# Image-major token rows in DRAM, two-column slot indices, filler matmuls, and a reordered expert pipeline

A Trainium2 kernel in raw Bass, reviewed for correctness before it was run.

## The reference

~~~python
import numpy as np
import jax
import jax.numpy as jnp
def _softmax(x, axis=-1):
    return jax.nn.softmax(x, axis=axis)
def _gelu(x):
    return jax.nn.gelu(x, approximate=True)
def _silu(x):
    return jax.nn.silu(x)
def _sigmoid(x):
    return jax.nn.sigmoid(x)
def _layernorm(x, axis=-1, eps=1e-05):
    m = jnp.mean(x, axis=axis, keepdims=True)
    v = jnp.var(x, axis=axis, keepdims=True)
    return (x - m) / jnp.sqrt(v + eps)
def _scatter_add(tgt, idx, src, axis=0):
    return tgt.at[idx].add(src)
def _segment_sum(src, seg, n):
    return jax.ops.segment_sum(src, seg, n)
kernel_name = 'mk_metaformer_d1_conv_nchw512_r4_dc0041'
def setup_inputs(seed: int=0):
    np.random.seed(seed)
    _w = jnp.asarray
    def _rec_inputs():
        import jax
        import jax.numpy as jnp
        _gk = jax.random.key(seed)
        x = -0.0002091 + 1 * jax.random.normal(jax.random.fold_in(_gk, 1), (16, 128, 28, 28), jnp.float32)
        return x
    x = _rec_inputs()
    def _L0_conv_setup():
        import jax, jax.numpy as jnp
        import numpy as np
        from jax import lax
        EPS = 1e-05
        DW_THRESH = 4.0
        PW_THRESH = 0.001
        C_IN = 128
        C_OUT = 128
        def _bn(x, g, b, m, v):
            inv = g * lax.rsqrt(v + EPS)
            return x * inv[None, :, None, None] + (b - m * inv)[None, :, None, None]
        def _prune(x, thresh):
            amax = jnp.max(jnp.abs(x), axis=(2, 3), keepdims=True)
            return jnp.where(amax < thresh, jnp.zeros_like(x), x)
        key = jax.random.key(seed)
        ks = jax.random.split(key, 8)
        B, H, W = (16, 28, 28)
        x = jax.random.normal(ks[0], (B, C_IN, H, W), dtype=jnp.float32)
        dw_w = jax.random.normal(ks[1], (C_IN, 1, 3, 3), dtype=jnp.float32) * 0.1
        dw_b = jax.random.normal(ks[2], (C_IN,), dtype=jnp.float32) * 0.1
        bn1_g = jnp.ones((C_IN,), jnp.float32)
        bn1_b = jnp.zeros((C_IN,), jnp.float32)
        bn1_m = jnp.zeros((C_IN,), jnp.float32)
        bn1_v = jnp.ones((C_IN,), jnp.float32)
        pw_w = jax.random.normal(ks[3], (C_OUT, C_IN, 1, 1), dtype=jnp.float32) * 0.05
        pw_b = jax.random.normal(ks[4], (C_OUT,), dtype=jnp.float32) * 0.1
        bn2_g = jnp.ones((C_OUT,), jnp.float32)
        bn2_b = jnp.zeros((C_OUT,), jnp.float32)
        bn2_m = jnp.zeros((C_OUT,), jnp.float32)
        bn2_v = jnp.ones((C_OUT,), jnp.float32)
        return dict(x=x, dw_w=dw_w, dw_b=dw_b, bn1_g=bn1_g, bn1_b=bn1_b, bn1_m=bn1_m, bn1_v=bn1_v, pw_w=pw_w, pw_b=pw_b, bn2_g=bn2_g, bn2_b=bn2_b, bn2_m=bn2_m, bn2_v=bn2_v)
    _L0_conv_all = _L0_conv_setup()
    _L0_conv_in = {k: v for k, v in _L0_conv_all.items() if k in ('dw_w', 'dw_b', 'bn1_g', 'bn1_b', 'bn1_m', 'bn1_v', 'pw_w', 'pw_b', 'bn2_g', 'bn2_b', 'bn2_m', 'bn2_v')}
    del _L0_conv_all
    def _L0_ffn_setup():
        import jax, jax.numpy as jnp
        import numpy as np
        B, T, D = (4, 2048, 128)
        E, F, CAP = (8, 512, 1024)
        key = jax.random.key(seed)
        ks = jax.random.split(key, 6)
        s = 0.02
        return {'x': jax.random.normal(ks[0], (B, T, D), dtype=jnp.float32), 'Wr': jax.random.normal(ks[1], (D, E), dtype=jnp.float32) * s, 'W1': jax.random.normal(ks[2], (E, D, F), dtype=jnp.float32) * s, 'b1': jax.random.normal(ks[3], (E, F), dtype=jnp.float32) * s, 'W2': jax.random.normal(ks[4], (E, F, D), dtype=jnp.float32) * s, 'b2': jax.random.normal(ks[5], (E, D), dtype=jnp.float32) * s}
    _L0_ffn_all = _L0_ffn_setup()
    _L0_ffn_in = {k: v for k, v in _L0_ffn_all.items() if k in ('Wr', 'W1', 'b1', 'W2', 'b2')}
    del _L0_ffn_all
    return {'x': x, 'L0_conv_dw_w': _L0_conv_in['dw_w'], 'L0_conv_dw_b': _L0_conv_in['dw_b'], 'L0_conv_bn1_g': _L0_conv_in['bn1_g'], 'L0_conv_bn1_b': _L0_conv_in['bn1_b'], 'L0_conv_bn1_m': _L0_conv_in['bn1_m'], 'L0_conv_bn1_v': _L0_conv_in['bn1_v'], 'L0_conv_pw_w': _L0_conv_in['pw_w'], 'L0_conv_pw_b': _L0_conv_in['pw_b'], 'L0_conv_bn2_g': _L0_conv_in['bn2_g'], 'L0_conv_bn2_b': _L0_conv_in['bn2_b'], 'L0_conv_bn2_m': _L0_conv_in['bn2_m'], 'L0_conv_bn2_v': _L0_conv_in['bn2_v'], 'L0_ffn_Wr': _L0_ffn_in['Wr'], 'L0_ffn_W1': _L0_ffn_in['W1'], 'L0_ffn_b1': _L0_ffn_in['b1'], 'L0_ffn_W2': _L0_ffn_in['W2'], 'L0_ffn_b2': _L0_ffn_in['b2']}
def reference(x, L0_conv_dw_w, L0_conv_dw_b, L0_conv_bn1_g, L0_conv_bn1_b, L0_conv_bn1_m, L0_conv_bn1_v, L0_conv_pw_w, L0_conv_pw_b, L0_conv_bn2_g, L0_conv_bn2_b, L0_conv_bn2_m, L0_conv_bn2_v, L0_ffn_Wr, L0_ffn_W1, L0_ffn_b1, L0_ffn_W2, L0_ffn_b2):
    import jax
    import jax.numpy as jnp
    def _L0_conv_ref(x, dw_w, dw_b, bn1_g, bn1_b, bn1_m, bn1_v, pw_w, pw_b, bn2_g, bn2_b, bn2_m, bn2_v):
        import jax, jax.numpy as jnp
        import numpy as np
        from jax import lax
        EPS = 1e-05
        DW_THRESH = 4.0
        PW_THRESH = 0.001
        C_IN = 128
        C_OUT = 128
        def _bn(x, g, b, m, v):
            inv = g * lax.rsqrt(v + EPS)
            return x * inv[None, :, None, None] + (b - m * inv)[None, :, None, None]
        def _prune(x, thresh):
            amax = jnp.max(jnp.abs(x), axis=(2, 3), keepdims=True)
            return jnp.where(amax < thresh, jnp.zeros_like(x), x)
        dn = ('NCHW', 'OIHW', 'NCHW')
        h = lax.conv_general_dilated(x, dw_w, window_strides=(1, 1), padding=((1, 1), (1, 1)), feature_group_count=C_IN, dimension_numbers=dn)
        h = h + dw_b[None, :, None, None]
        h = jax.nn.relu(_bn(h, bn1_g, bn1_b, bn1_m, bn1_v))
        h = _prune(h, DW_THRESH)
        h = lax.conv_general_dilated(h, pw_w, window_strides=(1, 1), padding=((0, 0), (0, 0)), dimension_numbers=dn)
        h = h + pw_b[None, :, None, None]
        h = jax.nn.relu(_bn(h, bn2_g, bn2_b, bn2_m, bn2_v))
        h = _prune(h, PW_THRESH)
        return h
    def _L0_ffn_ref(x, Wr, W1, b1, W2, b2):
        import jax, jax.numpy as jnp
        import numpy as np
        B, T, D = (4, 2048, 128)
        E, F, CAP = (8, 512, 1024)
        Bb, Tt, Dd = x.shape
        N = Bb * Tt
        C = min(CAP, N)
        x_flat = x.reshape(N, Dd)
        logits = x_flat @ Wr
        probs = jax.nn.softmax(logits, axis=0)
        vals, idx = jax.lax.top_k(probs.T, C)
        selected = x_flat[idx]
        h = jax.nn.gelu(jnp.einsum('ecd,edf->ecf', selected, W1) + b1[:, None, :], approximate=False)
        out_e = jnp.einsum('ecf,efd->ecd', h, W2) + b2[:, None, :]
        weighted = vals[..., None] * out_e
        output = jnp.zeros_like(x_flat).at[idx.reshape(-1)].add(weighted.reshape(-1, Dd))
        return output.reshape(Bb, Tt, Dd)
    def _gn(v, G=32, eps=1e-05):
        B_, C_, H_, W_ = v.shape
        g = v.reshape(B_, G, C_ // G, H_, W_)
        m = jnp.mean(g, axis=(2, 3, 4), keepdims=True)
        s = jnp.var(g, axis=(2, 3, 4), keepdims=True)
        return ((g - m) / jnp.sqrt(s + eps)).reshape(v.shape)
    def _ln_c(v, eps=1e-06):
        m = jnp.mean(v, axis=1, keepdims=True)
        s = jnp.var(v, axis=1, keepdims=True)
        return (v - m) / jnp.sqrt(s + eps)
    def _ln_t(v, eps=1e-05):
        m = jnp.mean(v, axis=-1, keepdims=True)
        s = jnp.var(v, axis=-1, keepdims=True)
        return (v - m) / jnp.sqrt(s + eps)
    def _to_tokens(v):
        B_, C_, H_, W_ = v.shape
        return v.reshape(B_, C_, H_ * W_).transpose(0, 2, 1)
    def _from_tokens(t, like):
        B_, C_, H_, W_ = like.shape
        return t.transpose(0, 2, 1).reshape(B_, C_, H_, W_)
    x = x + _L0_conv_ref(_ln_c(x), L0_conv_dw_w, L0_conv_dw_b, L0_conv_bn1_g, L0_conv_bn1_b, L0_conv_bn1_m, L0_conv_bn1_v, L0_conv_pw_w, L0_conv_pw_b, L0_conv_bn2_g, L0_conv_bn2_b, L0_conv_bn2_m, L0_conv_bn2_v)
    t = _to_tokens(x)
    t = t + _L0_ffn_ref(_ln_t(t), L0_ffn_Wr, L0_ffn_W1, L0_ffn_b1, L0_ffn_W2, L0_ffn_b2)
    x = _from_tokens(t, x)
    return x
_drawn_inputs = setup_inputs
def setup_inputs(seed=0):
    import zlib
    import numpy as np
    out = dict(_drawn_inputs(seed))
    spreads = {'L0_conv_bn1_g': (1.0, 0.2),
     'L0_conv_bn1_b': (0.0, 0.1),
     'L0_conv_bn1_m': (0.0, 0.1),
     'L0_conv_bn1_v': (1.0, 0.2),
     'L0_conv_bn2_g': (1.0, 0.6),
     'L0_conv_bn2_b': (0.0, 0.1),
     'L0_conv_bn2_m': (0.0, 0.1),
     'L0_conv_bn2_v': (1.0, 0.6)}
    factors = {'L0_ffn_Wr': 64.0,
     'L0_ffn_W1': 64.0,
     'L0_ffn_b1': 64.0,
     'L0_ffn_W2': 64.0,
     'L0_ffn_b2': 64.0}
    for name, (base, spread) in spreads.items():
        noise = np.random.default_rng([zlib.crc32(name.encode()), seed]).standard_normal(out[name].shape)
        drawn = base * np.exp(spread * noise) if base else spread * noise
        out[name] = jnp.asarray(drawn.astype(out[name].dtype))
    for name, factor in factors.items():
        out[name] = (out[name] * factor).astype(out[name].dtype)
    return out
~~~

## The kernel before

This version passed the check below.

Parts that the change does not touch are left out, as marked.

~~~python
from contextlib import ExitStack
import concourse.bass as bass
from concourse import mybir
ALU = mybir.AluOpType
ACT = mybir.ActivationFunctionType
AX_X = mybir.AxisListType.X
F32 = mybir.dt.float32
F16 = mybir.dt.float16
I32 = mybir.dt.int32
U32 = mybir.dt.uint32
ds = bass.ds
B, C, H, W = 16, 128, 28, 28
HW = H * W
P = 112
TPI = HW // P
TILES = B * TPI
N = B * HW
E, F, CAP = 8, 512, 1024
SB = CAP // 128
FT = F // 128
ROW = C + E + 2
INV, SHIFT = C + E, C + E + 1
HALF = HW // 2
LINES = H // 2
PW = W + 2
HS = CAP // 2
HC = C // 2
LOWER = (LINES + 2) * PW
DW_THRESH, PW_THRESH = 4.0, 0.001
BN_EPS, LN_C_EPS, LN_T_EPS = 1e-5, 1e-6, 1e-5
BANK_TILES = (range(4), range(4, TPI))
PE_TAPS = 6
TAPS = [(dy, dx) for dy in range(3) for dx in range(3)]
DVE_TAPS = len(TAPS) - PE_TAPS
LOOP_FIRST, LOOP_END, LAST_PAIR = 4, B // 2 - 1, B // 2 + 1
LAST, LAST_BUT_ONE = B - 1, B - 2
ROUNDS = 16
OFFSET = HW / 2
LIMIT = float(CAP - B * OFFSET)
UNROLL = 5
BUFS = 4
ENDS = 4
SECOND = E // 2
FOLD_SPOTS = (range(0, 4), range(4, 10), range(10, B))
STORED_BY_SP = 8
LAST_TILES = (TPI - 1) * B
HALVES = ((0, 4), (4, 8))
FIRST_PIECES = ((0, 1), (1, 4), (4, 8))
def pieces(e):
    return FIRST_PIECES if e == 0 else HALVES
def pieces_before(e):
    return sum(len(pieces(k)) for k in range(e))
def found(e, half):
# ... lines 54 to 67 left out
def image(pair, u, lag):
# ... lines 69 to 71 left out
    return active, img, o % 2, use
def since(number, first):
    return not isinstance(number, int) or number >= first
def build(nc, x, dw_w, dw_b, bn1_g, bn1_b, bn1_m, bn1_v, pw_w, pw_b, bn2_g, bn2_b, bn2_m, bn2_v,
# ... lines 76 to 80 left out
    with ExitStack() as ctx:
        def sb(name, shape, dt=F32):
            return ctx.enter_context(nc.sbuf_tensor(name, shape, dt))
        def sem(name):
            return ctx.enter_context(nc.semaphore(name))
        def pair_of(name):
            return [sem(f"{name}{q}") for q in range(2)]
        rows_dram = nc.dram_tensor("token_rows", (N, ROW), F32).ap()
        y_dram = nc.dram_tensor("moe_sum", (N, C), F32).ap()
        late_dram = nc.dram_tensor("moe_sum_late", (N, C), F32).ap()
        late_t = late_dram.rearrange("(p i t) c -> p i t c", p=P, t=TPI)
        rows_t = rows_dram.rearrange("(p i t) c -> p i t c", p=P, t=TPI)
        y_t = y_dram.rearrange("(p i t) c -> p i t c", p=P, t=TPI)
        psA, psB, psC, psD = (ctx.enter_context(nc.psum_tensor(f"ps{n}", [128, 2, 512], F32)) for n in "ABCD")
        ident = sb("ident", [128, 128])
        ones = sb("ones", [128, 128])
        avg = sb("avg", [128, 128])
        before = sb("before", [P, P], F16)
        same_expert = sb("same_expert", [128, 128])
        mod_i = sb("mod_i", [128, 128], I32)
        tile_row = sb("tile_row", [P, P])
        part_i = sb("part_i", [P, 3], I32)
# ... lines 103 to 159 left out
        neg_max = sb("neg_max", [128, E])
        logits_T = sb("logits_T", [P, E * P])
        s_lt = sb("s_lt", [P, P])
        s_eq = sb("s_eq", [P, P])
        s_run = sb("s_run", [P, 2, P], F16)
        s_tie = sb("s_tie", [P, P])
        top = sb("top", [128, E])
        s_edge = sb("s_edge", [P, 2])
        need = sb("need", [P, 1], I32)
        s_abs = sb("s_abs", [P, P + 1], F16)
        s_from = sb("s_from", [P, CAP], F16)
        s_to = sb("s_to", [P, CAP], F16)
        s_in = sb("s_in", [P, CAP], F16)
        s_cmp = sb("s_cmp", [128, SB, P])
        s_p = sb("s_p", [128, SB])
        slot_idx = sb("slot_idx", [128, E, SB], U32)
        w1 = sb("w1", [128, 2, F])
        w2 = sb("w2", [128, 2, FT * C])
        picked = sb("picked", [128, 2, SB, ROW])
# ... lines 179 to 433 left out
        def _(act):
# ... lines 435 to 446 left out
            def step(pair, u):
# ... lines 448 to 482 left out
                if isinstance(img1, int) and img1 == 0:
                    act.wait_ge(s_wps, 1)
                    nc.scalar.activation(pw_T[:, :], psD[:, 0, 0:128], ACT.Copy)
                    nc.scalar.activation(b1_T[:, :], psD[:, 0, 128:128 + E * FT], ACT.Copy).then_inc(s_wsb, 1)
                if on1:
                    if isinstance(img1, int) and img1 == 0:
# ... lines 489 to 496 left out
                if on3:
                    if since(img3, 2):
                        act.wait_ge(s_x1, img3 - 1)
                    for h in range(2):
                        act.wait_ge(s_pw, img3 * 2 + h + 1)
                        nc.scalar.activation(act2[:, q3, h * HALF:(h + 1) * HALF], psB[:, h, 0:HALF], ACT.Relu,
                                             bias=fold[:, 9:10], scale=fold[:, 5:6]).then_inc(s_h2, 1)
                    if since(img3, 1):
                        act.wait_ge(s_kp2, img3)
                    act.wait_ge(s_sg1, img3 + 1)
                    act.wait_ge(s_h2, img3 * 2 + 2)
                    nc.scalar.activation(signs[:, :], act2[:, q3, :], ACT.Sign, bias=limits[:, 1:2],
                                         accum_out=keep2[:, 0:1]).then_inc(s_sg2, 1)
# ... lines 510 to 555 left out
            count_signs(ROUNDS - 1, True)
            def take_turned(e, h):
                act.wait_ge(s_pt, e * 2 + h + 1)
                nc.scalar.activation(picked_T[:, h * HS:(h + 1) * HS], psA[:, h, :], ACT.Copy).then_inc(s_ptc, 1)
            def gate_exps(e):
                for h in range(2):
                    act.wait_ge(s_gat[h][e % BUFS], e // BUFS * (8 * SB) + 8 * SB)
# ... lines 563 to 567 left out
            def last_gate_exps(h):
# ... lines 569 to 573 left out
                nc.scalar.activation(gate_e[:, 4 * h:4 * h + 4],
                                     picked_in[e % BUFS][:, 4 * h:4 * h + 4, C + e:C + e + 1].rearrange("s b a -> s (b a)"),
                                     ACT.Exp, bias=neg_max[:, ds(e, 1)]).then_inc(s_ge, 1)
            def load_gelu(k=0):
                nc.scalar.activation(warm[:, k:k + 1], eps_c[:, :], ACT.Gelu)
            def gelus(e, h, some=range(FT)):
                for f in some:
                    act.wait_ge(s_l1, e * (2 * FT) + (h * FT + f + 1))
                    act.sem_inc(s_act, 1)
                    nc.scalar.activation(hid[:, f, h * HS:(h + 1) * HS], hidden_bank[f], ACT.Gelu,
                                         bias=b1_T[:, ds(e * FT + f, 1)]).then_inc(s_gelu, 1)
            def expert(e):
                if e == 0:
                    take_turned(e, 0)
                    gelus(e, 0, range(2))
                    gate_exps(e)
                    load_gelu()
                    gelus(e, 0, range(2, FT))
                    take_turned(e, 1)
                    gelus(e, 1)
                elif e == E - 1:
                    last_gate_exps(0)
                    load_gelu()
                    gelus(e, 0)
                    last_gate_exps(1)
                    load_gelu(1)
                    take_turned(e, 1)
                    gelus(e, 1)
                else:
                    for h in range(2):
                        gelus(e, h)
                if e == E - 2:
                    take_turned(e + 1, 0)
                elif e < E - 2:
                    for h in range(2):
                        take_turned(e + 1, h)
                    gate_exps(e + 1)
                    load_gelu()
            load_gelu()
            act.wait_ge(s_lz, 16 * B)
            for e in range(E):
                expert(e)
            for b in range(SB):
                act.wait_ge(s_blk[b], 16)
                act.sem_inc(s_landed, 1)
            for img in range(STORED_BY_SP, B):
                act.wait_ge(s_fa, img + 1)
                act.dma_start(out_d[:, ds(img, 1), :], o_img[img % ENDS]).then_inc(s_fo[img % ENDS], 16)
        @block.tensor
        def _(pe):
            pe.wait_ge(s_ident, 1)
            def turn_weights():
# ... lines 626 to 628 left out
                nc.tensor.transpose(psD[:, 0, 128:128 + E * FT], b1_raw[:, :], ident[0:E * FT, 0:E * FT])
                nc.tensor.matmul(psD[:, 0, 384:384 + E], avg[:, :], wr_raw[:, :], start=True, stop=True).then_inc(s_wps, 1)
            def conv_taps(img, q, use):
                pe.wait_ge(s_pad, img * 2 + 2)
# ... lines 633 to 648 left out
            def step(pair, u):
# ... lines 650 to 653 left out
                if on:
                    if since(img, 1):
                        pe.wait_ge(s_pad, img * 2)
                    if since(img, 3):
                        pe.wait_ge(s_h2, img * 2 - 4)
                    for a, tiles in enumerate(BANK_TILES):
                        pe.wait_ge(s_n1, img * 2 + a + 1)
# ... lines 661 to 666 left out
                if on:
                    pe.wait_ge(s_wm, img + 1)
                    if since(img, 1):
                        pe.wait_ge(s_h2, img * 2)
                    for h in range(2):
                        if padded:
                            pe.wait_ge(s_pad, img * 2 + 5 + h)
                        nc.tensor.matmul(psB[:, h, 0:HALF], pw_masked[:, q, :], act1[:, q, h * HALF:(h + 1) * HALF],
                                         start=True, stop=True).then_inc(s_pw, 1)
                on, img, q, use = image(pair, u, 0)
                if on:
# ... lines 678 to 710 left out
            pe.wait_ge(s_lg, 1)
            pe.wait_ge(s_h2, 2 * B)
            by_tile = logits[:, :].rearrange("p (t k) -> p t k", t=TPI)
            for t in range(TPI):
                ins = nc.tensor.transpose(psA[:, t // 4, (t % 4) * P:(t % 4 + 1) * P], by_tile[:, t, :], ident[0:P, 0:P])
            ins.then_inc(s_sp, 1)
            pe.wait_ge(s_sd, 1)
            nc.tensor.transpose(psB[0:1, 0, 0:128], bmax[:, 0:1], ident[:, :]).then_inc(s_sp, 1)
            pe.wait_ge(s_sd, 2)
            nc.tensor.transpose(psB[:, 0, 128:129], mrow[:, 2, :], ident[0:1, 0:1]).then_inc(s_sp, 1)
            pe.wait_ge(s_n3, B)
            by_expert = logits[:, :].rearrange("p (k e) -> p e k", e=E)
# ... lines 723 to 730 left out
            def totals(r):
                pe.wait_ge(s_sgn, r + 1)
                nc.tensor.matmul(psA[:, 0, 0:4], half_same[:, :], sign_sum[:, :], start=True, stop=False)
                pe.wait_ge(s_cnt, r + 1)
                nc.tensor.matmul(psA[:, 0, 0:4], same16[:, :], cnt[:, :], start=False, stop=True).then_inc(s_tot, 1)
            with pe.Fori(0, (ROUNDS - 1) // UNROLL) as turn:
                for k in range(UNROLL):
                    totals(turn * UNROLL + k)
            pe.wait_ge(s_se, 1)
            nc.tensor.matmul(psB[:, 1, 0:1], same_expert[:, :], zsum[:, :], start=True, stop=True).then_inc(s_sp, 1)
            totals(ROUNDS - 1)
            pe.wait_ge(s_sd, 6)
            spread(3, tcol[:, 3:4])
            spread(0, tcol[:, 0:1])
            spread(1, tcol[:, 1:2]).then_inc(s_sp, 1)
            def ties(e):
                pe.wait_ge(s_pm, slot_steps(e) + 3)
                nc.tensor.matmul(psD[0:P, 0, 120:122], before[:, :], s_run[:, :, P - 1], start=True, stop=True).then_inc(s_tie1, 1)
            def slot_ranks(e):
                for number, (lo, hi) in enumerate(pieces(e)):
                    pe.wait_ge(s_own, pieces_before(e) + number + 1)
                    for b in range(lo, hi):
                        to = psA[:, 1, 0:P + 1] if (e, b) == (0, 0) else psD[:, b // 4, (b % 4) * 128:(b % 4) * 128 + P + 1]
                        ins = nc.tensor.matmul(to, s_in[:, b * 128:(b + 1) * 128], s_abs[:, :], start=True, stop=True)
                    ins.then_inc(s_g, 1)
            def turn_picked(e, h):
                if e == 1:
                    pe.wait_ge(s_yb, 1)
                pe.wait_ge(s_pn, e * 2 + h + 1)
                for b in range(4):
                    ins = nc.tensor.transpose(psA[:, h, b * 128:(b + 1) * 128], picked_in[e % BUFS][:, h * 4 + b, 0:C], ident[:, :])
                ins.then_inc(s_pt, 1)
            pe.wait_ge(s_ltc, 2)
            for e in range(2):
                if e:
                    pe.wait_ge(s_idx, pieces_before(e))
                ties(e)
                slot_ranks(e)
            def hidden(e, q, h, after, some=range(FT)):
                pe.wait_ge(s_ptc, e * 2 + h + 1)
                for f in some:
                    if h == 1:
                        pe.wait_ge(s_gelu, e * (2 * FT) + f + 1)
                    elif since(e, 1):
                        if f < 2:
                            pe.wait_ge(s_gelu, e * (2 * FT) + f - 3)
                        else:
                            pe.wait_ge(s_yb, e * 2 + f - 3)
                    nc.tensor.matmul(hidden_bank[f], w1[:, q, f * 128:(f + 1) * 128], picked_T[:, h * HS:(h + 1) * HS],
                                     start=True, stop=True).then_inc(s_l1, 1)
                    if f in after:
                        after[f](2 if e == 0 else e + 3)
            def down(e, q, h):
                first = isinstance(e, int) and e in (0, E - 1) and h == 0
                pe.wait_ge(s_gelu, e * (2 * FT) + FT if first else e * (2 * FT) + (FT + 3 + h))
                for b in range(4):
                    lo = h * HS + b * 128
                    for f in range(FT):
                        ins = nc.tensor.matmul((psA if first else psC)[:, h, b * C:(b + 1) * C], hid[:, f, lo:lo + 128],
                                               w2[:, q, f * C:(f + 1) * C], start=(f == 0), stop=(f == FT - 1))
                ins.then_inc(s_l2, 1)
            def first_ties(e):
                pe.wait_ge(s_idx, pieces_before(e))
                ties(e)
            def first_expert():
                pe.wait_ge(s_idx, pieces_before(2))
                ties(2)
                turn_picked(0, 0)
                pe.wait_ge(s_w1[0], 16)
                hidden(0, 0, 0, {2: slot_ranks})
                turn_picked(0, 1)
                hidden(0, 0, 1, {}, range(2))
                first_ties(3)
                pe.wait_ge(s_w2[0], 16)
                down(0, 0, 0)
                hidden(0, 0, 1, {}, range(2, FT))
                down(0, 0, 1)
                slot_ranks(3)
                for h in range(2):
                    turn_picked(1, h)
            def expert(e, q, use, ahead, another):
                pe.wait_ge(s_w1[q], use * 16 + 16)
                for h in range(2):
                    slot_work = ({2: first_ties}, {1: slot_ranks})[h] if ahead else {}
                    hidden(e, q, h, slot_work)
                if another:
                    for h in range(2):
                        turn_picked(e + 1, h)
                pe.wait_ge(s_w2[q], use * 16 + 16)
                down(e, q, 0)
                down(e, q, 1)
            def turn_first(img):
                region = fold_regions[img % 2]
                pe.wait_ge(s_yf[img], 16)
                for a, tiles in enumerate(BANK_TILES):
                    if img >= 2:
                        pe.wait_ge(s_fk, img * 2 + a - 3)
                    for t in tiles:
                        ins = nc.tensor.transpose(region[:, a, (t % 4) * P:(t % 4 + 1) * P],
                                                  sums_in[img][:, t * C:(t + 1) * C], ident[0:P, 0:P])
                    ins.then_inc(s_fd, 1)
            def last_expert(e, q, use):
                pe.wait_ge(s_w1[q], use * 16 + 16)
                pe.wait_ge(s_idx, pieces_before(E))
                for img in FOLD_SPOTS[0]:
                    turn_first(img)
# ... lines 837 to 854 left out
            pe.wait_ge(s_ptc, E * 2)
            pe.wait_ge(s_gelu, E * 2 * FT)
            pe.wait_ge(s_yb, 2 * E)
            for img in range(B):
# ... lines 859 to 866 left out
        def _(dve):
# ... lines 868 to 880 left out
            def moments_a(ln, row, cols):
# ... lines 882 to 886 left out
                nc.vector.tensor_tensor(sm[:, 2, cols], st[:, cols, 2], st[:, cols, 5], ALU.add)
                nc.vector.tensor_tensor(sm[:, 0, cols], st[:, cols, 1], st[:, cols, 4], ALU.add).then_inc(s_ma, 1)
            def moments_b(number, cols):
                dve.wait_ge(s_ma, number + 1)
                nc.vector.scalar_tensor_tensor(sm[:, 1, cols], sm[:, 1, cols], C / 4.0, sm[:, 1, cols], ALU.mult, ALU.mult)\
                    .then_inc(s_mb, 1)
            def moments_c(number, cols):
                dve.wait_ge(s_mb, number + 1)
                nc.vector.tensor_tensor(sm[:, 3, cols], sm[:, 1, cols], sm[:, 2, cols], ALU.add).then_inc(s_mom, 1)
            def inverse(ln, row, cols):
                if ln is not None:
# ... lines 898 to 900 left out
                nc.vector.reciprocal(sm[:, 5, cols], sm[:, 4, cols]).then_inc(s_inv, 1)
            def shift(number, cols):
                dve.wait_ge(s_inv, number + 1)
                nc.vector.scalar_tensor_tensor(sm[:, 6, cols], sm[:, 0, cols], -0.5, sm[:, 5, cols], ALU.mult, ALU.mult)\
                    .then_inc(s_sc, 1)
# ... lines 906 to 912 left out
            def first_tap(img, q, h):
                dve.wait_ge(s_conv, img + 1)
                if since(img, 2):
                    dve.wait_ge(s_h1, img - 1)
                ins = tap(q, 0, h, True).then_inc(s_taken, 1)
                if DVE_TAPS == 1 and h == 1:
                    dve.wait_ge(s_taken, img * 2 + 2)
                    dve.sem_inc(s_tap, 1)
            def later_tap(img, q, n):
                if n == 1:
                    dve.wait_ge(s_taken, img * 2 + 2)
                else:
                    dve.wait_ge(s_tapn, img * (DVE_TAPS - 2) + n - 1)
                tap(q, n, 0, False).then_inc(s_tapn if n < DVE_TAPS - 1 else s_tap, 1)
            pv = prm[:, 0:8].rearrange("c (n k) -> c k n", k=4)
            def setup_first():
                dve.wait_ge(s_prm, 16 * 13)
                nc.vector.tensor_scalar(fold[:, 0:2], pv[:, 3, :], BN_EPS, None, ALU.add).then_inc(s_bnv, 1)
                nc.vector.tensor_tensor(fold[:, 6:8], prm[:, 8:10], pv[:, 2, :], ALU.subtract).then_inc(s_tiny, 1)
            def setup_rest():
                dve.wait_ge(s_bns, 1)
                nc.vector.reciprocal(fold[:, 10:12], fold[:, 2:4]).then_inc(s_tiny, 1)
                dve.wait_ge(s_tiny, 2)
                nc.vector.tensor_tensor(fold[:, 4:6], fold[:, 10:12], pv[:, 0, :], ALU.mult).then_inc(s_tiny, 1)
                dve.wait_ge(s_tiny, 3)
                nc.vector.tensor_tensor(fold[:, 8:10], fold[:, 6:8], fold[:, 4:6], ALU.mult).then_inc(s_tiny, 1)
                dve.wait_ge(s_tiny, 4)
                nc.vector.tensor_tensor(fold[:, 8:10], fold[:, 8:10], pv[:, 1, :], ALU.add)
                dve.wait_ge(s_const, 1)
                nc.vector.tensor_tensor(ident_half[:, :], ident[:, 0:HC], ident[:, HC:C], ALU.add).then_inc(s_tiny, 1)
                dve.wait_ge(s_tiny, 5)
                for diag, taps in ((tap_diag, taps_w), (tap_turned, taps_turned)):
# ... lines 945 to 947 left out
                dve.wait_ge(s_wsb, 1)
                nc.vector.tensor_tensor(wr_c[:, :], wr_raw[:, :], psD[:, 0, 384:384 + E], ALU.subtract).then_inc(s_setup, 1)
            def setup_search():
                nc.vector.tensor_scalar(mod_i[:, :], mod_i[:, :], E - 1, None, ALU.bitwise_and).then_inc(s_tiny, 1)
                nc.vector.tensor_scalar(cand[:, :], round_bits[:, :], 29, None, ALU.logical_shift_left).then_inc(s_cand, 1)
                nc.vector.tensor_scalar(round_bits[:, :], round_bits[:, :], 27, None, ALU.logical_shift_left).then_inc(s_bits, 1)
                nc.vector.tensor_scalar(part_i[:, 1:2], part_i[:, 0:1], B - 1, None, ALU.bitwise_and)
                nc.vector.tensor_scalar(part_i[:, 2:3], part_i[:, 0:1], 4, None, ALU.logical_shift_right).then_inc(s_tiny, 1)
                dve.wait_ge(s_tiny, 7)
                nc.vector.scalar_tensor_tensor(tile_col[:, :], part_i[:, 1:2], float(TPI), part_i[:, 2:3], ALU.mult, ALU.add)\
                    .then_inc(s_tiny, 1)
                dve.wait_ge(s_tiny, 8)
                nc.vector.tensor_scalar(before[:, :], tile_row[:, :], tile_col[:, :], None, ALU.is_gt)
                nc.vector.tensor_copy(s_abs[:, P:P + 1], tile_col[:, :])
                nc.vector.tensor_scalar(same_expert[:, :], mod_i[:, :], 0, None, ALU.is_equal)
                nc.vector.tensor_scalar(same16[:, :], mod_i[:, :], 0, None, ALU.is_equal)
                nc.vector.tensor_scalar(half_same[:, :], mod_i[:, :], 0, 0.5, ALU.is_equal, ALU.mult)
            def row_logits_of(img, raw, scales):
                lg = logits[:, :].rearrange("p (t k) -> p t k", t=TPI)[:, :, ds(img * E, E)]
                return nc.vector.tensor_tensor(lg, raw, scales[:, 5, :].unsqueeze(2).to_broadcast([P, TPI, E]), ALU.mult)
            def finish_rows(q, scales):
                raw = rows_v[:, q, :, C:C + E]
                nc.vector.tensor_tensor(raw, raw, scales[:, 5, :].unsqueeze(2).to_broadcast([P, TPI, E]), ALU.mult)
                nc.vector.tensor_copy(rows_v[:, q, :, INV:SHIFT + 1], scales[:, 5:7, :].rearrange("p n t -> p t n")).then_inc(s_rl, 1)
            def step(pair, u):
# ... lines 973 to 991 left out
                if on3:
                    dve.wait_ge(s_sg1, img3 + 1)
                    nc.vector.tensor_scalar(keep1[:, 1:2], keep1[:, 0:1], 0.5 - HW, None, ALU.is_gt).then_inc(s_kp1, 1)
                    dve.wait_ge(s_kp1, img3 + 1)
                    if since(img3, 2):
                        dve.wait_ge(s_pw, img3 * 2 - 2)
                    if isinstance(img3, int) and img3 == 0:
                        dve.wait_ge(s_wsb, 1)
                    nc.vector.tensor_scalar(pw_masked[:, q3, :], pw_T[:, :], keep1[:, 1:2], None, ALU.mult).then_inc(s_wm, 1)
                if on5:
                    row_stats(img5, q5)
# ... lines 1003 to 1014 left out
                if on3:
                    dve.wait_ge(s_sg2, img3 + 1)
                    nc.vector.tensor_scalar(keep2[:, 1:2], keep2[:, 0:1], 0.5 - HW, None, ALU.is_gt).then_inc(s_kp2, 1)
                    dve.wait_ge(s_kp2, img3 + 1)
                    dve.wait_ge(s_xres[q3], use3 * 16 + 16)
# ... lines 1020 to 1022 left out
                    nc.vector.scalar_tensor_tensor(x1[:, q3, :], act2[:, q3, :], keep2[:, 1:2], x_res[:, q3, :],
                                                   ALU.mult, ALU.add).then_inc(s_x1, 1)
                if isinstance(img0, int) and img0 == 0:
                    setup_first()
            def last_rows():
# ... lines 1028 to 1031 left out
                row_logits_of(third, rows_v[:, third % 2, :, C:C + E], row_sm)
                dve.wait_ge(s_sc, number + 1)
                finish_rows(third % 2, row_sm)
                dve.wait_ge(s_n3, second + 1)
# ... lines 1036 to 1052 left out
                row_logits_of(last, last_logits, row_sm).then_inc(s_lg, 1)
                dve.wait_ge(s_sc, number + 2)
                finish_rows(second % 2, ln_sm)
                dve.wait_ge(s_n3, B)
# ... lines 1057 to 1075 left out
            nc.vector.tensor_scalar(dist[:, 0:4 * P], la, mcol[:, :], -1.0, ALU.subtract, ALU.mult)
            nc.vector.tensor_scalar(dist[:, 4 * P:HW], lb, mcol[:, :], -1.0, ALU.subtract, ALU.mult).then_inc(s_sd, 1)
            dve.wait_ge(s_sd, 3)
            nc.vector.tensor_scalar(odd_dist[:, :], dist[:, :].bitcast(I32), 1, None, ALU.bitwise_or).then_inc(s_odd, 1)
# ... lines 1080 to 1083 left out
            def search_round(r):
# ... lines 1085 to 1092 left out
                nc.vector.scalar_tensor_tensor(fitting[:, :, :], sums.unsqueeze(1).to_broadcast([128, 4, 4]), LIMIT,
                                               nested[:, :, :].bitcast(F32), ALU.is_lt, ALU.mult).then_inc(s_fit, 1)
                nc.vector.tensor_scalar(round_bits[:, :], round_bits[:, :], 2, None, ALU.logical_shift_right).then_inc(s_bits, 1)
                dve.wait_ge(s_fit, r + 1)
# ... lines 1097 to 1100 left out
            dve.wait_ge(s_cand, ROUNDS)
            count(1, cand[:, 2:3], HW, OFFSET).then_inc(s_cnt, 1)
            dve.wait_ge(s_sp, 5)
            nc.vector.reciprocal(tcol[:, 3:4], psB[:, 1, 0:1]).then_inc(s_sd, 1)
            dve.wait_ge(s_tot, ROUNDS)
            nc.vector.tensor_scalar(lacking[:, 1:4], psA[:, 0, 1:4], -1.0, LIMIT, ALU.mult, ALU.add).then_inc(s_end, 1)
            nc.vector.scalar_tensor_tensor(fitting[:, 0, 0:1], psA[:, 0, 1:2], LIMIT, cand[:, 2:3].bitcast(F32),
                                           ALU.is_lt, ALU.mult).then_inc(s_end, 1)
            dve.wait_ge(s_end, 1)
            nc.vector.scalar_tensor_tensor(lacking[:, 0:1], lacking[:, 1:2], 0.0, lacking[:, 3:4], ALU.is_le, ALU.mult)\
# ... lines 1111 to 1120 left out
                return bc[0:P, n, ds(e, 1)]
            def slots_a(e):
                distances, steps = logits_T[:, ds(e * P, P)], slot_steps(e)
                nc.vector.tensor_scalar(s_eq[:, :], distances, col(0, e), None, ALU.is_equal).then_inc(s_pm, 1)
                nc.vector.tensor_scalar(s_lt[:, :], distances, col(0, e), None, ALU.is_lt).then_inc(s_pm, 1)
                dve.wait_ge(s_pm, steps + 1)
                nc.vector.tensor_tensor_scan(s_run[:, 1, :], ones[0:P, 0:P], s_eq[:, :], 0.0, ALU.mult, ALU.add)
                dve.wait_ge(s_pm, steps + 2)
                nc.vector.tensor_tensor_scan(s_run[:, 0, :], ones[0:P, 0:P], s_lt[:, :], 0.0, ALU.mult, ALU.add).then_inc(s_pm, 1)
            less_ahead, ties_ahead = psD[0:P, 0, 120:121], psD[0:P, 0, 121:122]
            def slots_b(e):
                steps = slot_steps(e)
                dve.wait_ge(s_tie1, e + 1)
                nc.vector.tensor_scalar(s_tie[:, :], s_run[:, 1, :], ties_ahead, col(1, e), ALU.add, ALU.min).then_inc(s_pm, 1)
                nc.vector.tensor_scalar(s_edge[:, 0:1], ties_ahead, col(1, e), less_ahead, ALU.min, ALU.add).then_inc(s_pm, 1)
                dve.wait_ge(s_pm, steps + 4)
                nc.vector.scalar_tensor_tensor(s_edge[:, 1:2], s_run[:, 0, P - 1:P], less_ahead, s_tie[:, P - 1:P],
                                               ALU.add, ALU.add).then_inc(s_pm, 1)
                nc.vector.scalar_tensor_tensor(s_abs[:, 0:P], s_run[:, 0, :], less_ahead, s_tie[:, :], ALU.add, ALU.add)
            def blocks_needed(e):
                last = slice(LAST_TILES, P)
                dve.wait_ge(s_pm, slot_steps(e) + 6)
                nc.vector.tensor_scalar(need[last, :], s_edge[last, 1:2], 1.0, 127.0, ALU.max, ALU.add).then_inc(s_need, 1)
                dve.wait_ge(s_need, 1)
                nc.vector.tensor_scalar(need[last, :], need[last, :], 7, None, ALU.logical_shift_right).then_inc(s_need, 1)
            def slots_in(e, number):
                lo, hi = pieces(e)[number]
                slots, steps = slice(lo * 128, hi * 128), slot_steps(e)
                dve.wait_ge(s_pm, steps + 5)
                nc.vector.tensor_scalar(s_from[:, slots], slot_row[:, slots], s_edge[:, 0:1], None, ALU.is_ge)
                dve.wait_ge(s_pm, steps + 6)
                nc.vector.tensor_scalar(s_to[:, slots], slot_row[:, slots], s_edge[:, 1:2], None, ALU.is_lt).then_inc(s_pm, 1)
                dve.wait_ge(s_pm, steps + 7 + number)
                nc.vector.tensor_tensor(s_in[:, slots], s_from[:, slots], s_to[:, slots], ALU.mult).then_inc(s_own, 1)
            def slots_out(e, number):
                lo, hi = pieces(e)[number]
                ranks = (psA if (e, number) == (0, 0) else psD)[:, :, :].rearrange("p a (b k) -> p (a b) k", k=128)
                ranks = ranks[:, 4:5, :] if (e, number) == (0, 0) else ranks[:, lo:hi, :]
                blocks, done = slice(lo, hi), (pieces_before(e) + number) * 2
                dve.wait_ge(s_g, pieces_before(e) + number + 1)
                nc.vector.tensor_tensor(s_cmp[:, blocks, :], ranks[:, :, 0:P],
                                        slot_col[:, blocks].unsqueeze(2).to_broadcast([128, hi - lo, P]), ALU.is_le).then_inc(s_pd, 1)
                dve.wait_ge(s_pd, done + 1)
                nc.vector.reduce_sum(s_p[:, blocks], s_cmp[:, blocks, :], AX_X).then_inc(s_pd, 1)
                dve.wait_ge(s_pd, done + 2)
                nc.vector.scalar_tensor_tensor(slot_idx[:, e, blocks], s_p[:, blocks], float(TILES), ranks[:, :, P],
                                               ALU.mult, ALU.add).then_inc(s_idx, 1)
            def slots_c(e):
                for number in range(len(pieces(e))):
                    slots_in(e, number)
            def slots_d(e):
                for number in range(len(pieces(e))):
                    slots_out(e, number)
            def norm_picked(e, h):
                k = e % BUFS
                dve.wait_ge(s_gat[h][k], e // BUFS * (8 * SB) + 8 * SB)
# ... lines 1177 to 1183 left out
            slots_in(0, 0)
            slots_in(0, 1)
            slots_out(0, 0)
            slots_in(0, 2)
            slots_out(0, 1)
            slots_out(0, 2)
            slots_a(1)
            slots_b(1)
            slots_c(1)
            slots_d(1)
            norm_picked(0, 0)
            slots_a(2)
            slots_b(2)
            norm_picked(0, 1)
            slots_c(2)
            slots_d(2)
            def bias_out(e, h):
                dve.wait_ge(s_l2, e * 2 + h + 1)
                sums = psA if isinstance(e, int) and e in (0, E - 1) and h == 0 else psC
                nc.vector.tensor_tensor(y_sum[:, 4 * h:4 * h + 4, :], sums[:, h, :].rearrange("s (b d) -> s b d", d=C),
                                        b2_rows[:, ds(e, 1), :].to_broadcast([128, 4, C]), ALU.add).then_inc(s_yb, 1)
            def weigh(e, q, use, h):
                dve.wait_ge(s_gt, e + 1 + (h if e == E - 1 else 0))
                dve.wait_ge(s_yb, e * 2 + h + 1)
                if since(e, 2):
                    dve.wait_ge(s_sca[q], use * (16 * SB))
                nc.vector.tensor_tensor(y_rows[:, q, 4 * h:4 * h + 4, :], y_sum[:, 4 * h:4 * h + 4, :],
                                        gate[:, 4 * h:4 * h + 4].unsqueeze(2).to_broadcast([128, 4, C]), ALU.mult).then_inc(s_yr, 1)
            def expert(e, q, use, ahead):
                if e < E - 2:
                    norm_picked(e + 1, 0)
                    norm_picked(e + 1, 1)
                if ahead:
                    slots_a(e + 3)
                    slots_b(e + 3)
                    slots_c(e + 3)
                    if e + 3 == E - 1:
                        blocks_needed(e + 3)
                    slots_d(e + 3)
                dve.wait_ge(s_ge, e + 1)
                if since(e, 1):
                    dve.wait_ge(s_yr, e * 2)
                nc.vector.tensor_scalar(gate[:, :], gate_e[:, :], bc[:, 3, ds(e, 1)], None, ALU.mult).then_inc(s_gt, 1)
                if e == E - 2:
                    norm_picked(e + 1, 0)
                bias_out(e, 0)
                weigh(e, q, use, 0)
                bias_out(e, 1)
                weigh(e, q, use, 1)
            dve.wait_ge(s_b2, 16)
            dve.wait_ge(s_ge, 1)
            nc.vector.tensor_scalar(gate[:, :], gate_e[:, :], bc[:, 3, 0:1], None, ALU.mult).then_inc(s_gt, 1)
            slots_a(3)
            slots_b(3)
            bias_out(0, 0)
            weigh(0, 0, 0, 0)
            slots_c(3)
            norm_picked(1, 0)
            norm_picked(1, 1)
            bias_out(0, 1)
            weigh(0, 0, 0, 1)
            slots_d(3)
            def add_first(img):
                for a, (lo, n) in enumerate(((0, 4 * P), (4 * P, 3 * P))):
                    dve.wait_ge(s_fd, img * 2 + a + 1)
                    kept = x1_all[:, img * HW + lo:img * HW + lo + n]
                    nc.vector.tensor_tensor(kept, fold_regions[img % 2][:, a, 0:n], kept, ALU.add).then_inc(s_fk, 1)
            def last_expert(e, q, use):
                for q_of in range(2):
# ... lines 1253 to 1281 left out
_INS = ['x', 'L0_conv_dw_w', 'L0_conv_dw_b', 'L0_conv_bn1_g', 'L0_conv_bn1_b', 'L0_conv_bn1_m', 'L0_conv_bn1_v',
        'L0_conv_pw_w', 'L0_conv_pw_b', 'L0_conv_bn2_g', 'L0_conv_bn2_b', 'L0_conv_bn2_m', 'L0_conv_bn2_v',
        'L0_ffn_Wr', 'L0_ffn_W1', 'L0_ffn_b1', 'L0_ffn_W2', 'L0_ffn_b2']
_OUTS = [((B, C, H, W), 'float32')]
def kernel(**inputs):
# ... lines 1287 to 1292 left out
    for name in _INS:
        a = _np.ascontiguousarray(inputs[name])
        arrays[f"in_{name}_dram"] = a
        args.append(nc.dram_tensor(f"in_{name}_dram", a.shape, _mybir.dt.from_np(a.dtype), kind="ExternalInput").ap())
    for i, (shape, dtype) in enumerate(_OUTS):
        dt = _mybir.dt.from_np(_np.dtype(dtype))
        args.append(nc.dram_tensor(f"out_{i}_dram", shape, dt, kind="ExternalOutput").ap())
# ... lines 1300 to 1304 left out
~~~

## The change

The three DRAM token tables are laid out image by image, so a row number becomes `i*784 + p*7 + t`. The slot search now carries the image offset and the tile number in two columns of `s_abs` and combines them in two vector steps. Filler matmuls keep TensorE active through the slot search. The first expert and expert `E - 3` are rescheduled on TensorE, ScalarE and VectorE so that norms, transposes, gate exponentials and rank matmuls wait less on one another.

~~~diff
--- before.py
+++ after.py
@@ -87,11 +87,11 @@
             return [sem(f"{name}{q}") for q in range(2)]
         rows_dram = nc.dram_tensor("token_rows", (N, ROW), F32).ap()
         y_dram = nc.dram_tensor("moe_sum", (N, C), F32).ap()
         late_dram = nc.dram_tensor("moe_sum_late", (N, C), F32).ap()
-        late_t = late_dram.rearrange("(p i t) c -> p i t c", p=P, t=TPI)
-        rows_t = rows_dram.rearrange("(p i t) c -> p i t c", p=P, t=TPI)
-        y_t = y_dram.rearrange("(p i t) c -> p i t c", p=P, t=TPI)
+        late_t = late_dram.rearrange("(i p t) c -> p i t c", p=P, t=TPI)
+        rows_t = rows_dram.rearrange("(i p t) c -> p i t c", p=P, t=TPI)
+        y_t = y_dram.rearrange("(i p t) c -> p i t c", p=P, t=TPI)
         psA, psB, psC, psD = (ctx.enter_context(nc.psum_tensor(f"ps{n}", [128, 2, 512], F32)) for n in "ABCD")
         ident = sb("ident", [128, 128])
         ones = sb("ones", [128, 128])
         avg = sb("avg", [128, 128])
@@ -165,9 +165,9 @@
         s_tie = sb("s_tie", [P, P])
         top = sb("top", [128, E])
         s_edge = sb("s_edge", [P, 2])
         need = sb("need", [P, 1], I32)
-        s_abs = sb("s_abs", [P, P + 1], F16)
+        s_abs = sb("s_abs", [P, P + 2], F16)
         s_from = sb("s_from", [P, CAP], F16)
         s_to = sb("s_to", [P, CAP], F16)
         s_in = sb("s_in", [P, CAP], F16)
         s_cmp = sb("s_cmp", [128, SB, P])
@@ -584,14 +584,16 @@
                                          bias=b1_T[:, ds(e * FT + f, 1)]).then_inc(s_gelu, 1)
             def expert(e):
                 if e == 0:
                     take_turned(e, 0)
-                    gelus(e, 0, range(2))
+                    gelus(e, 0)
+                    take_turned(e, 1)
+                    gelus(e, 1, range(2))
                     gate_exps(e)
                     load_gelu()
-                    gelus(e, 0, range(2, FT))
-                    take_turned(e, 1)
-                    gelus(e, 1)
+                    gelus(e, 1, range(2, FT))
+                    gate_exps(e + 1)
+                    load_gelu()
                 elif e == E - 1:
                     last_gate_exps(0)
                     load_gelu()
                     gelus(e, 0)
@@ -606,10 +608,11 @@
                     take_turned(e + 1, 0)
                 elif e < E - 2:
                     for h in range(2):
                         take_turned(e + 1, h)
-                    gate_exps(e + 1)
-                    load_gelu()
+                    if e:
+                        gate_exps(e + 1)
+                        load_gelu()
             load_gelu()
             act.wait_ge(s_lz, 16 * B)
             for e in range(E):
                 expert(e)
@@ -744,14 +747,14 @@
             spread(0, tcol[:, 0:1])
             spread(1, tcol[:, 1:2]).then_inc(s_sp, 1)
             def ties(e):
                 pe.wait_ge(s_pm, slot_steps(e) + 3)
-                nc.tensor.matmul(psD[0:P, 0, 120:122], before[:, :], s_run[:, :, P - 1], start=True, stop=True).then_inc(s_tie1, 1)
+                nc.tensor.matmul(psD[0:P, 0, 124:126], before[:, :], s_run[:, :, P - 1], start=True, stop=True).then_inc(s_tie1, 1)
             def slot_ranks(e):
                 for number, (lo, hi) in enumerate(pieces(e)):
                     pe.wait_ge(s_own, pieces_before(e) + number + 1)
                     for b in range(lo, hi):
-                        to = psA[:, 1, 0:P + 1] if (e, b) == (0, 0) else psD[:, b // 4, (b % 4) * 128:(b % 4) * 128 + P + 1]
+                        to = psA[:, 1, 0:P + 2] if (e, b) == (0, 0) else psD[:, b // 4, (b % 4) * 128:(b % 4) * 128 + P + 2]
                         ins = nc.tensor.matmul(to, s_in[:, b * 128:(b + 1) * 128], s_abs[:, :], start=True, stop=True)
                     ins.then_inc(s_g, 1)
             def turn_picked(e, h):
                 if e == 1:
@@ -759,14 +762,21 @@
                 pe.wait_ge(s_pn, e * 2 + h + 1)
                 for b in range(4):
                     ins = nc.tensor.transpose(psA[:, h, b * 128:(b + 1) * 128], picked_in[e % BUFS][:, h * 4 + b, 0:C], ident[:, :])
                 ins.then_inc(s_pt, 1)
+            def keep_busy(n):
+                for _ in range(n):
+                    nc.tensor.matmul(psC[:, 0, :], same16[0:P, :], slot_row[:, 0:512], start=True, stop=True)
             pe.wait_ge(s_ltc, 2)
-            for e in range(2):
-                if e:
-                    pe.wait_ge(s_idx, pieces_before(e))
-                ties(e)
-                slot_ranks(e)
+            ties(0)
+            slot_ranks(0)
+            pe.wait_ge(s_h2, 2 * B)
+            keep_busy(4)
+            pe.wait_ge(s_idx, pieces_before(1))
+            ties(1)
+            keep_busy(4)
+            slot_ranks(1)
+            keep_busy(6)
             def hidden(e, q, h, after, some=range(FT)):
                 pe.wait_ge(s_ptc, e * 2 + h + 1)
                 for f in some:
                     if h == 1:
@@ -792,19 +802,17 @@
             def first_ties(e):
                 pe.wait_ge(s_idx, pieces_before(e))
                 ties(e)
             def first_expert():
-                pe.wait_ge(s_idx, pieces_before(2))
-                ties(2)
                 turn_picked(0, 0)
                 pe.wait_ge(s_w1[0], 16)
-                hidden(0, 0, 0, {2: slot_ranks})
+                hidden(0, 0, 0, {1: first_ties, 3: slot_ranks})
                 turn_picked(0, 1)
                 hidden(0, 0, 1, {}, range(2))
-                first_ties(3)
                 pe.wait_ge(s_w2[0], 16)
                 down(0, 0, 0)
                 hidden(0, 0, 1, {}, range(2, FT))
+                first_ties(3)
                 down(0, 0, 1)
                 slot_ranks(3)
                 for h in range(2):
                     turn_picked(1, h)
@@ -813,13 +821,15 @@
                 for h in range(2):
                     slot_work = ({2: first_ties}, {1: slot_ranks})[h] if ahead else {}
                     hidden(e, q, h, slot_work)
                 if another:
-                    for h in range(2):
+                    for h in range(1 if e == E - 3 else 2):
                         turn_picked(e + 1, h)
                 pe.wait_ge(s_w2[q], use * 16 + 16)
                 down(e, q, 0)
                 down(e, q, 1)
+                if e == E - 3:
+                    turn_picked(e + 1, 1)
             def turn_first(img):
                 region = fold_regions[img % 2]
                 pe.wait_ge(s_yf[img], 16)
                 for a, tiles in enumerate(BANK_TILES):
@@ -957,9 +967,10 @@
                 nc.vector.scalar_tensor_tensor(tile_col[:, :], part_i[:, 1:2], float(TPI), part_i[:, 2:3], ALU.mult, ALU.add)\
                     .then_inc(s_tiny, 1)
                 dve.wait_ge(s_tiny, 8)
                 nc.vector.tensor_scalar(before[:, :], tile_row[:, :], tile_col[:, :], None, ALU.is_gt)
-                nc.vector.tensor_copy(s_abs[:, P:P + 1], tile_col[:, :])
+                nc.vector.tensor_scalar(s_abs[:, P:P + 1], part_i[:, 1:2], float(HW), None, ALU.mult)
+                nc.vector.tensor_copy(s_abs[:, P + 1:P + 2], part_i[:, 2:3])
                 nc.vector.tensor_scalar(same_expert[:, :], mod_i[:, :], 0, None, ALU.is_equal)
                 nc.vector.tensor_scalar(same16[:, :], mod_i[:, :], 0, None, ALU.is_equal)
                 nc.vector.tensor_scalar(half_same[:, :], mod_i[:, :], 0, 0.5, ALU.is_equal, ALU.mult)
             def row_logits_of(img, raw, scales):
@@ -1126,9 +1137,9 @@
                 dve.wait_ge(s_pm, steps + 1)
                 nc.vector.tensor_tensor_scan(s_run[:, 1, :], ones[0:P, 0:P], s_eq[:, :], 0.0, ALU.mult, ALU.add)
                 dve.wait_ge(s_pm, steps + 2)
                 nc.vector.tensor_tensor_scan(s_run[:, 0, :], ones[0:P, 0:P], s_lt[:, :], 0.0, ALU.mult, ALU.add).then_inc(s_pm, 1)
-            less_ahead, ties_ahead = psD[0:P, 0, 120:121], psD[0:P, 0, 121:122]
+            less_ahead, ties_ahead = psD[0:P, 0, 124:125], psD[0:P, 0, 125:126]
             def slots_b(e):
                 steps = slot_steps(e)
                 dve.wait_ge(s_tie1, e + 1)
                 nc.vector.tensor_scalar(s_tie[:, :], s_run[:, 1, :], ties_ahead, col(1, e), ALU.add, ALU.min).then_inc(s_pm, 1)
@@ -1155,17 +1166,19 @@
             def slots_out(e, number):
                 lo, hi = pieces(e)[number]
                 ranks = (psA if (e, number) == (0, 0) else psD)[:, :, :].rearrange("p a (b k) -> p (a b) k", k=128)
                 ranks = ranks[:, 4:5, :] if (e, number) == (0, 0) else ranks[:, lo:hi, :]
-                blocks, done = slice(lo, hi), (pieces_before(e) + number) * 2
+                blocks, done = slice(lo, hi), (pieces_before(e) + number) * 3
                 dve.wait_ge(s_g, pieces_before(e) + number + 1)
                 nc.vector.tensor_tensor(s_cmp[:, blocks, :], ranks[:, :, 0:P],
                                         slot_col[:, blocks].unsqueeze(2).to_broadcast([128, hi - lo, P]), ALU.is_le).then_inc(s_pd, 1)
                 dve.wait_ge(s_pd, done + 1)
                 nc.vector.reduce_sum(s_p[:, blocks], s_cmp[:, blocks, :], AX_X).then_inc(s_pd, 1)
                 dve.wait_ge(s_pd, done + 2)
-                nc.vector.scalar_tensor_tensor(slot_idx[:, e, blocks], s_p[:, blocks], float(TILES), ranks[:, :, P],
-                                               ALU.mult, ALU.add).then_inc(s_idx, 1)
+                nc.vector.scalar_tensor_tensor(s_p[:, blocks], s_p[:, blocks], float(TPI), ranks[:, :, P],
+                                               ALU.mult, ALU.add).then_inc(s_pd, 1)
+                dve.wait_ge(s_pd, done + 3)
+                nc.vector.tensor_tensor(slot_idx[:, e, blocks], s_p[:, blocks], ranks[:, :, P + 1], ALU.add).then_inc(s_idx, 1)
             def slots_c(e):
                 for number in range(len(pieces(e))):
                     slots_in(e, number)
             def slots_d(e):
@@ -1189,13 +1202,14 @@
             slots_out(0, 2)
             slots_a(1)
             slots_b(1)
             slots_c(1)
-            slots_d(1)
+            slots_out(1, 0)
             norm_picked(0, 0)
+            slots_out(1, 1)
             slots_a(2)
+            norm_picked(0, 1)
             slots_b(2)
-            norm_picked(0, 1)
             slots_c(2)
             slots_d(2)
             def bias_out(e, h):
                 dve.wait_ge(s_l2, e * 2 + h + 1)
@@ -1211,8 +1225,9 @@
                                         gate[:, 4 * h:4 * h + 4].unsqueeze(2).to_broadcast([128, 4, C]), ALU.mult).then_inc(s_yr, 1)
             def expert(e, q, use, ahead):
                 if e < E - 2:
                     norm_picked(e + 1, 0)
+                if e < E - 3:
                     norm_picked(e + 1, 1)
                 if ahead:
                     slots_a(e + 3)
                     slots_b(e + 3)
@@ -1229,15 +1244,17 @@
                 bias_out(e, 0)
                 weigh(e, q, use, 0)
                 bias_out(e, 1)
                 weigh(e, q, use, 1)
+                if e == E - 3:
+                    norm_picked(e + 1, 1)
             dve.wait_ge(s_b2, 16)
             dve.wait_ge(s_ge, 1)
             nc.vector.tensor_scalar(gate[:, :], gate_e[:, :], bc[:, 3, 0:1], None, ALU.mult).then_inc(s_gt, 1)
             slots_a(3)
-            slots_b(3)
             bias_out(0, 0)
             weigh(0, 0, 0, 0)
+            slots_b(3)
             slots_c(3)
             norm_picked(1, 0)
             norm_picked(1, 1)
             bias_out(0, 1)
~~~

## The check

The check is the build for the chip, then a run in the instruction-level simulator with its race detector on. The run must end, and the outputs must be finite and agree with the reference within bounds. The ways it can end:

A. it passes
B. a data race: two accesses to the same memory (SBUF, PSUM or DRAM) that nothing orders, a PSUM bank conflict among them
C. a semaphore race: a wait that different increments can meet, or an increment or clear that is not ordered with a wait and can change what the wait sees
D. deadlock or hang: instructions wait on each other for ever, whether the build finds the cycle, the simulator stops, or the run times out
E. NaN or inf turns up in an output or on the way
F. wrong values: finite, but they differ from the reference by more than the check allows
G. a read of memory that was never written or still holds another tile's data, or an access out of bounds
H. the build refuses the kernel: no space, an operand or instruction that the hardware rules do not allow, or a check of the builder such as low-precision accumulation
I. the chip stops the program with an error

## The review, before the run

**Row numbers.** `rows_t`, `y_t` and `late_t` change together, so gather, scatter and fold see one mapping. Partition q of the slot search is `t*16 + i`. Column P holds `part_i[:, 1:2] * 784` and column P+1 holds `part_i[:, 2:3]`. The fp16 risk is `i*784`, at most 11760. Since 784 = 16·49, the value is 16·735 at most, and 735 fits in 11 bits, so it is exact. The matmul picks one tile per slot. `s_p*7 + i*784`, then `+ t`, peaks at 11760 + 777 + 6 = 12543 = N-1. Slot order still comes from `tile_col`, so `before` and `blocks_needed` stay valid.

**psD columns.** A rank block now fills columns 0..113 of its 128, and the tie sums sit at 124:126. PE writer and both DVE views moved together. The (0,0) piece uses `psA[:, 1, 0:P + 2]`, and `ranks[:, 4:5, :]` covers it.

**s_pd.** Each piece now makes three increments. `done` uses `* 3`, with waits at +1, +2 and +3. `s_idx` still rises once per piece, on the last instruction that reads `ranks`, so PE's `s_idx` waits still protect psD.

**keep_busy.** It writes `psC[:, 0, :]`. Earlier psC users are closed by the `s_lg`, `s_n3`, `s_h2` and `s_ltc` waits and by `s_own` from the in-order DVE. The waits in `hidden` and `down` imply that `hidden_bank[2]` shares this bank. That next writer is also PE, and it starts with `start=True`. Nobody reads the filler. `same16` was already used by `totals`; `slot_row` is ordered through DVE's own read before `s_own`. K=112, M=128, N=512 fits one bank. The dtype of `slot_row` is not visible. An fp32 `slot_row` against `same16` would be refused, but the choice of `same16` over fp32 `same_expert` suggests fp16.

**First expert.**
- PE: turn(0,0), f0, f1, ties(2), f2, f3, ranks(2), turn(0,1), h1 f0-1, down(0,0), h1 f2-3, ties(3), down(0,1), ranks(3).
- DVE: out(1,0), norm(0,0), out(1,1), a(2), norm(0,1), b(2), c(2), d(2), gate, a(3), bias and weigh half 0, b(3), c(3), norm(1), bias half 1, d(3).
- ties(2) needs `s_idx` 5 and a(2), both ahead of b(2). ranks(2) needs c(2), before DVE waits on `s_ge`.
- `gate_exps(0)` needs h1 f0-1, whose PE chain needs only d(2)'s predecessors. No cycle.
- ties(3) needs `s_idx` 7 and a(3). DVE reaches b(3) after down(0,0), which PE issues first. No cycle.
- `s_gelu` still counts f0..f3 of half 0, then half 1, so waits 4 and 8 mean what they did.

**gate_exps(1) earlier.** It reuses `gate_e`, read by DVE for expert 0. For experts 1 to 4 `norm_picked` precedes the gate multiply, so the turn chain does not protect `gate_e` there; the omitted body must wait on `s_gt`. That wait is met right after `s_ge` 1. The `if e:` guard prevents a duplicate.

**Expert E-3 (5).** `s_pn` order stays (6,0), (6,1), (7,0). norm(6,1) follows weigh(5,1); turn(6,1) follows down(5,1), which DVE needs first. ACT takes both halves before `gate_exps(6)`, and nothing in expert 5 needs that. psA bank 1 is free because `hidden(5, h=1)` waited for `s_ptc` 12.

**WAR on search buffers.** `slots_out(1, 1)` waits for all of ranks(1) before `slots_a(2)`, `slots_b(2)` and `slots_c(2)` rewrite `s_run`, `s_abs` and `s_in`. d(2) does the same before expert 3.

**Uninitialised reads.** Both new `s_abs` columns are written in setup after `s_tiny` 8.

**Least trust.** The omitted code: any whole-table reshape of the `_t` views that merges `i` with `t` would now be refused, and so would an fp32 `slot_row`. Per-image slices are unaffected; `s_lz` at `16 * B` fits one zeroing DMA per image.

A 0.79, B 0.06, C 0.02, D 0.04, E 0.01, F 0.03, G 0.01, H 0.04, I 0.00

Forecast: A.

## The result

The version failed with a data race.

~~~text
RaceCondition: Single-core race (core 0)
WRITE(warm) without proper synchronization with prior op WRITE(warm) which is Activation instruction #358, but this WRITE is only synchronized with Activation instructions through #357.
Prior Instruction I-1707 : ACT Activation out=[dt.float32@warm_set:[[2, 128], [1, 1]]] in=[dt.float32@eps_c_set:[[1, 128], [1, 1]], 0, 1, 0] func=ActivationFunctionType.Gelu 
Current Instruction I-1719 : ACT Activation out=[dt.float32@warm_set:[[2, 128], [1, 1]]] in=[dt.float32@eps_c_set:[[1, 128], [1, 1]], 0, 1, 0] func=ActivationFunctionType.Gelu 
~~~

## The repair

A later version passed the same check. Against the failing version:

~~~diff
--- before.py
+++ after.py
@@ -583,19 +583,19 @@
                     nc.scalar.activation(hid[:, f, h * HS:(h + 1) * HS], hidden_bank[f], ACT.Gelu,
                                          bias=b1_T[:, ds(e * FT + f, 1)]).then_inc(s_gelu, 1)
             def expert(e):
                 if e == 0:
                     take_turned(e, 0)
                     gelus(e, 0)
                     take_turned(e, 1)
                     gelus(e, 1, range(2))
                     gate_exps(e)
-                    load_gelu()
+                    load_gelu(1)
                     gelus(e, 1, range(2, FT))
                     gate_exps(e + 1)
                     load_gelu()
                 elif e == E - 1:
                     last_gate_exps(0)
                     load_gelu()
                     gelus(e, 0)
                     last_gate_exps(1)
                     load_gelu(1)
~~~

## Why

**The fault.** `load_gelu` runs a throwaway Gelu that writes one column of `warm`: `nc.scalar.activation(warm[:, k:k + 1], eps_c[:, :], ACT.Gelu)`. It has no `then_inc`. In the code shown, ScalarE learns that it has finished through a wait on something that follows from the completion of a later ScalarE instruction. The change put two such calls on column 0 close together in the `e == 0` branch:

- `gate_exps(e)`, then `load_gelu()`
- `gelus(e, 1, range(2, FT))`
- `gate_exps(e + 1)`, then `load_gelu()`

**What ScalarE learns between the two writes.**

1. The two gelus wait for `s_l1` 7 and 8. TensorE issues those matmuls in `hidden(0, 0, 1, {}, range(2, FT))` after waiting for `s_gelu` 3 and 4. The `down(0, 0, 0)` before them waits for `s_gelu` 4.
2. `s_gelu` 4 is the last gelu of half 0. It precedes the half 1 gelus for f = 0 and 1, `gate_exps(0)` and the first of the two `load_gelu()` calls. These waits therefore prove nothing about that call.
3. `gate_exps(1)` waits for `s_gat`, the landing of expert 1's gather. The slot indices for that gather come from `slots_out(1, …)`, which VectorE issues before it waits for `s_ge`.
4. The remaining waits of `gate_exps` are left out. A wait for `s_gt` there would show that VectorE had passed `dve.wait_ge(s_ge, 1)`, so that expert 0's gate exponentials were done. The first `load_gelu()` comes directly after them.

This fits the message to the instruction: the prior write is #358, and the later one "is only synchronized with Activation instructions through #357". The proof ends one instruction short.

**Why the earlier version passed.** There, `gelus(e, 0, range(2, FT))`, `take_turned(e, 1)` and all of `gelus(e, 1)` came between the first call and the next. The half 1 matmul for f = 2 waited for `s_gelu` 3, a gelu after that call. Both `take_turned(1, h)` also came before `gate_exps(1)`. They wait for `s_pt` from `turn_picked(1, h)`, which TensorE issues after `down(0, 0, 1)`, and that waits for `s_gelu` 0 + 4 + 3 + 1 = 8. The change moved the second `load_gelu()` ahead of those `take_turned` calls, so that proof now arrives too late.

**The repair.** It is one line: the first call in the branch becomes `load_gelu(1)`. The two close writes now go to different columns of `warm`, which the step of 2 in the message shows to be two wide.

The other neighbours are ordered. The previous write to column 0 is the `load_gelu()` before the expert loop, and `s_l1` 7 implies `s_gelu` 3, which is later than it. The next write to column 1 is in the `E - 1` branch, with all the middle experts' waits between.

No wait is added. The two instructions are still unordered, but they no longer share bytes. The conflict is thus removed rather than hidden, and it never concerned data that the code shown reads. The repair has no other lines, so the rest of the change passed the same check untouched.

**Not settled.** The body of `gate_exps` is left out, so the `s_gt` step is an inference from #357. The message prints no column offset, so which two calls it means follows from the code and from the repair.

## On a chip

Most likely only the checker objects: both instructions write the same Gelu of `eps_c` to the same bytes, no line shown reads `warm`, and the calls appear to serve only to load the activation table early. This rests on the code and the tool message, and on the Trainium skill's "PSUM — Partial Sum Buffer", which gives ScalarE's queue as strict FIFO; no chip run is shown.

## The review in hindsight

The review missed the fault and gave B 0.06. The step that stopped short is "**gate_exps(1) earlier.** It reuses `gate_e`", which ends "That wait is met right after `s_ge` 1. The `if e:` guard prevents a duplicate." It followed `gate_e` through the move and stopped there. The `load_gelu()` that moved along with `gate_exps(e + 1)` also writes a buffer, and `warm` is in none of the review's paragraphs. It was taken without checking that a dummy write needs no ordering.

The very wait the review relied on shows the gap. `s_ge` 1 vouches for the gate exponentials, and the first `load_gelu()` comes just after them. The waits 3 and 4 on `s_gelu` in `hidden` vouch for less.

The code held a hint too. The `E - 1` branch has a similar pattern, two preloads with gelus and gate exponentials between, and it already writes `load_gelu(1)` the second time. The review's deadlock and counter work on the first expert was not contradicted by the later pass.

## What to carry to other kernels

When instructions are reordered on one engine other than TensorE, list every buffer they write, scratch and warm-up targets included, and find for each pair of writes to the same bytes the wait or explicit drain that proves the first one finished. A semaphore proves completion only up to the instruction that raised it, so a write issued just after that instruction, with no increment of its own, is not covered. In the run above, two writes by the same engine to the same column were refused on that ground, and giving the nearby write its own column was enough to pass.
